# A change to a kernel

A Trainium2 kernel in raw Bass. Each change is traced through the code before it is run; then its result is given, and at the end why.

## The inputs

From the reference program:

~~~python
kernel_name = 'mk_adj_preln_d4_adj_r2_9d6167'
~~~

The reference program's inputs, by name, type and shape:

~~~text
x: float32 [4096, 128]
adj: float32 [4096, 4096]
L0_gnn_t: float32 [1]
L0_gnn_alpha: float32 [1]
L0_gnn_W: float32 [128, 128]
L0_gnn_b: float32 [128]
L1_gnn_ff0_w: float32 [2, 128, 128]
L1_gnn_ff1_w: float32 [2, 128, 128]
L1_gnn_attn_w: float32 [2, 256]
L1_gnn_g1: float32 [128]
L1_gnn_b1: float32 [128]
L1_gnn_g2: float32 [128]
L1_gnn_b2: float32 [128]
L2_gnn_cmt_weight: float32 [4096]
L2_gnn_W: float32 [128, 128]
L2_gnn_a: float32 [256]
~~~

## The kernel

This version passes the check below. Parts that the changes do not touch are left out, as marked.

~~~python
from contextlib import ExitStack
import concourse.bass as bass
from concourse import mybir
P = 128
ALU = mybir.AluOpType
ACT = mybir.ActivationFunctionType
F32 = mybir.dt.float32
U8 = mybir.dt.uint8
AX_X = mybir.AxisListType.X
EPS = 1e-5
class Steps:
    def __init__(self, eng, sem):
        self.eng, self.sem, self.done, self.extra = eng, sem, 0, None
    def mark(self, ins):
        ins.then_inc(self.sem, 1)
        self.done += 1
    def wait(self):
        self.eng.wait_ge(self.sem, self.done if self.extra is None else self.extra + self.done)
    def then(self, ins):
        self.mark(ins)
        self.wait()
    def enter(self, turn, per_turn):
        self.start, self.per_turn, self.extra = self.done, per_turn, turn * per_turn
    def leave(self, turns):
        assert self.done - self.start == self.per_turn, (self.done - self.start, self.per_turn)
        self.done, self.extra = self.start + self.per_turn * turns, None
def graph_layers(nc, x, adj, adj_t, diag, alpha, w0_t, bias0, ff0, ff0_t, ff1_t, attn, g1, b1, g2, b2,
                 w2, w2_t, a2, out, inputs1):
    N, D = x.shape
    T = N // P
    Q = 4
    S = T // Q
    QC = S * P
    DW = D + 1
    PW = D + 4
    HEADS = 2
    BANK = 512
    NB = (S + 2) // 3
    STREAM = 4
    FIRST = 8
    DEEP = 32
    LATE = 2
    EB = 3
    WEIGHTS = 15
    WARM = 38
    with ExitStack() as ctx:
        def sb(name, shape, dt=F32):
            return ctx.enter_context(nc.sbuf_tensor(name, shape, dt))
        def sem(name):
            return ctx.enter_context(nc.semaphore(name))
        mask = sb("mask", [P, T * N], U8)
        X = sb("X", [P, T, D])
        G = sb("G", [P, 2, T, DW])
        ring = sb("ring", [P, 5, QC])
        U = sb("U", [P, S * DW])
        V = sb("V", [P, S, D])
        ident = sb("ident", [P, P])
# ... lines 58 to 66 left out
        scale = sb("scale", [P, S])
        shift = sb("shift", [P, S])
# ... lines 69 to 72 left out
        dsub = sb("dsub", [P, T])
        R = ring[:, 0, :]
        E = [ring[:, 1 + i, :] for i in range(EB)]
        spare = ring[:, 4, :]
        w0T = spare[:, 0:D]
# ... lines 78 to 81 left out
        ff0raw = [spare[:, o + (1 + h) * D:o + (2 + h) * D] for h in range(HEADS)]
        w2raw = spare[:, o + 3 * D:o + 4 * D]
# ... lines 84 to 88 left out
        U3 = U[:, :].rearrange("p (s d) -> p s d", d=DW)
        flat = U[:, 0:S * D]
        g1c, b1c, g2c, b2c, alphac, restc, top, bigc, wbias, vbias = [cols[:, i:i + 1] for i in range(10)]
        twice, apart, squares = [parts[:, i, :] for i in range(3)]
        attnc = cols[:, 10:16]
# ... lines 94 to 99 left out
        acc = ctx.enter_context(nc.psum_tensor("acc", [P, NB, BANK], F32))
        turn = ctx.enter_context(nc.psum_tensor("turn", [P, 2 * BANK], F32))
        mix = ctx.enter_context(nc.psum_tensor("mix", [P, NB, BANK], F32))
        mixed = mix[:, 0:2, :].rearrange("p b c -> p (b c)")
        mixed3 = mixed.rearrange("p (s d) -> p s d", d=D)
        one = mix[:, 2, 0:P]
        SLOPE = {1: 0.01, 2: 0.01, 3: 0.2}
        rank = {1: score1[:, :, 0], 2: score1[:, :, 1], 3: score2[:, :, 0]}
        row = {1: score1[:, :, 2], 2: score1[:, :, 3], 3: score2[:, :, 1]}
        EARLY = T - S
# ... lines 110 to 113 left out
        x_first, rest_normal = sem("x_first"), sem("rest_normal")
        x_loaded = [sem(f"x_loaded{q}") for q in range(Q)]
        w0_loaded, weights_loaded, w2_loaded = sem("w0_loaded"), sem("weights_loaded"), sem("w2_loaded")
        saved, back, stored = sem("saved"), sem("back"), sem("stored")
        last_made = sem("last_made")
        slot_loaded = [sem(f"slot_loaded{i}") for i in range(STREAM)]
        deep_loaded = [sem(f"deep_loaded{i}") for i in range(DEEP)]
        first_loaded = [sem(f"first_loaded{i}") for i in range(FIRST)]
        consts_made, ident_zero, dve_step = sem("consts_made"), sem("ident_zero"), sem("dve_step")
        qv_summed, qv_placed, qv2_placed = sem("qv_summed"), sem("qv_placed"), sem("qv2_placed")
        f_var, f_dev, f_scale, f_norm = sem("f_var"), sem("f_dev"), sem("f_scale"), sem("f_norm")
        f2_var, f2_dev, f2_scale, f2_in = sem("f2_var"), sem("f2_dev"), sem("f2_scale"), sem("f2_in")
        f_turned, f_wide, f_projected, f_placed = sem("f_turned"), sem("f_wide"), sem("f_projected"), sem("f_placed")
        top_placed, top_spread, bias_made, row_shifted = sem("top_placed"), sem("top_spread"), sem("bias_made"), sem("row_shifted")
        rq_shifted, fix_made = sem("rq_shifted"), sem("fix_made")
        v_made, w_made, r_made = sem("v_made"), sem("w_made"), sem("r_made")
        g_scaled = [sem(f"g_scaled{part}") for part in range(Q)]
        half_summed, mean_ready, mean_spread, mean_kept = sem("half_summed"), sem("mean_ready"), sem("mean_spread"), sem("mean_kept")
        fall_made, fold_made, fixed_v, fixed_w = sem("fall_made"), sem("fold_made"), sem("fixed_v"), sem("fixed_w")
        acc_paused = [sem(f"acc_paused{b}") for b in range(NB - 1)]
        acc_scaled = sem("acc_scaled")
        rq_ready, rows_spread, rows_kept = sem("rq_ready"), sem("rows_spread"), sem("rows_kept")
        mask_made, slot_used, e_made, e_used, deep_used = sem("mask_made"), sem("slot_used"), sem("e_made"), sem("e_used"), sem("deep_used")
        acc_summed = [sem(f"acc_summed{b}") for b in range(NB)]
        acc_taken = sem("acc_taken")
        own_made = sem("own_made")
# ... lines 140 to 144 left out
        block = ctx.enter_context(nc.Block())
        def fixed(v):
            return isinstance(v, int)
        def span(t, start, n):
            return t[:, start:start + n] if fixed(start) else t[:, bass.ds(start, n)]
        def blocks(t, q, n=S, at=0):
            return span(t, q * S + at, n)
        def width(b):
            return min(3, S - 3 * b)
        def last_of(q):
            return fixed(q) and q == Q - 1
        def tile0(q, k):
            return ring[:, k % STREAM, :] if last_of(q) else stream0[:, k % FIRST, :]
        def loaded0(q, k):
            if last_of(q):
                return slot_loaded[k % STREAM], (k // STREAM + 1) * 16
            return first_loaded[k % FIRST], (q * (T // FIRST) + k // FIRST + 1) * 16
        def quarters(eng, first, last, body, steps=None, per_turn=0):
            with eng.Fori(first, last + 1) as q:
                if steps:
                    steps.enter(q - first if first else q, per_turn)
                body(q)
            if steps:
                steps.leave(last + 1 - first)
        def wait(eng, signal, count):
            if not fixed(count) or count > 0:
                eng.wait_ge(signal, count)
        @block.sync
        def _(sp):
            def load_x(t, n, loaded):
                sp.dma_start(X[:, t:t + n, :], x[t * P:(t + n) * P, :].rearrange("(s p) d -> p s d", p=P)).then_inc(loaded, 16)
            def layer0(q, some=range(T)):
                L = STREAM if last_of(q) else FIRST
# ... lines 178 to 188 left out
            def layer3(q):
                for k in range(T):
                    if not fixed(q):
                        if k == T - 1:
                            sp.wait_ge(acc_summed[NB - 1], q + 4 * Q)
                        else:
                            sp.wait_ge(deep_used, (q - 1) * (T - 1) + k + 1)
                    sp.dma_start(stream3[:, k, :], span(adj[k * P:(k + 1) * P, :], q * QC, QC)).then_inc(deep_loaded[k], 16)
# ... lines 197 to 210 left out
            def bring_back(q):
                if fixed(q):
                    sp.wait_ge(post_done, 2 * Q)
                else:
                    sp.wait_ge(f_turned, q + 3 * Q)
                sp.dma_start(V[:, :, :].rearrange("p s d -> p (s d)"), span(inputs1, q * QC, QC)).then_inc(back, 16)
# ... lines 217 to 244 left out
        def _(pe):
            def products(n, k, lhs, g, done, fix, some=range(S)):
                for s in some:
                    b = s // 3
                    if fix and k == EARLY and s % 3 == 0:
                        pe.wait_ge(acc_scaled, fix * NB - NB + b + 1)
                    if k == 0 and s % 3 == 0:
                        wait(pe, acc_taken, n * NB - NB + b + 1 if not (fixed(n) and n == 0) else 0)
                    mm = pe.matmul(acc[:, b, (s % 3) * DW:(s % 3) * DW + DW], lhs[:, s * P:(s + 1) * P], g,
                                   start=(k == 0 and s % 3 == 0), stop=(k == T - 1), skip_group_check=True)
                    if k == T - 1 and (s % 3 == 2 or s == S - 1):
                        mm.then_inc(acc_summed[b], 1)
                    elif s == S - 1:
                        mm.then_inc(done, 1)
                    elif fix and k == EARLY - 1 and s % 3 == 2:
                        mm.then_inc(acc_paused[b], 1)
            def spread(col, dst):
                return pe.transpose(dst, col.broadcast_to([P, P]), ident[:, :])
            def turn_v():
                for s in range(S):
                    mm = pe.transpose(turn[:, s * P:(s + 1) * P], V[:, s, :], ident[:, :])
                return mm
            def feed(p, weights, wide, spreads, posts):
                def turned():
                    pe.wait_ge(f_norm, p + 1)
                    if fixed(p) and p == 0:
                        pe.wait_ge(rest_normal, 1)
                    wait(pe, rows_kept, spreads)
                    turn_v().then_inc(f_turned, 1)
                def project():
                    pe.wait_ge(f_wide, p + 1)
                    if fixed(p) and p == 2 * Q:
                        pe.wait_ge(bias_made, late_top[2])
                    wait(pe, f_placed, p)
                    wait(pe, post_done, posts)
                    for s in range(S):
                        mm = pe.matmul(mix[:, s // 3, (s % 3) * PW:(s % 3) * PW + wide],
                                       U[:, s * P:(s + 1) * P], weights, start=True, stop=True,
                                       skip_group_check=True)
                    mm.then_inc(f_projected, 1)
                return turned, project
            def post1(j, spreads, feeds):
                def turned():
                    pe.wait_ge(n_norm, j + 1)
                    pe.wait_ge(rows_kept, spreads)
                    turn_v().then_inc(n_turned, 1)
                def apply(h):
                    pe.wait_ge(n_wide, j + 1)
                    pe.wait_ge(f_placed, feeds)
                    for s in range(S):
                        mm = pe.matmul(mixed[:, s * P:(s + 1) * P], U[:, s * P:(s + 1) * P], ff1T[:, h, :],
                                       start=True, stop=True, skip_group_check=True)
                    mm.then_inc(ff_done, 1)
                return turned, apply
            def spread_top(i):
                pe.wait_ge(top_placed, i)
                spread(top, one).then_inc(top_spread, 1)
            def spread_rows(m, feeds=0):
                wait(pe, f_wide, feeds)
                pe.wait_ge(rq_ready, m + 1)
                wait(pe, rows_kept, m)
                for s in range(S):
                    mm = spread(rq[:, s:s + 1], turn[:, s * P:(s + 1) * P])
                mm.then_inc(rows_spread, 1)
            def run(h, q, hooks):
                n = q + h * Q
                for k in range(T):
                    if h == 0:
                        pe.wait_ge(*loaded0(q, k))
                        if fixed(q) and q == 0 and k % S == 0:
                            pe.wait_ge(f_placed, k // S + 1)
                        lhs, used = tile0(q, k), slot_used
                    elif h == 4:
                        pe.wait_ge(deep_loaded[k % DEEP], (q * (T // DEEP) + k // DEEP + 1) * 16)
                        if fixed(q) and q == 0 and k % S == 0:
                            pe.wait_ge(f_norm, 4 * Q + k // S + 1)
                        lhs, used = stream3[:, k % DEEP, :], deep_used
                    else:
                        pe.wait_ge(e_made, (n - Q) * T + k + 1)
                        if fixed(q) and q == 0 and k % S == 0:
                            if h == 2:
                                pe.wait_ge(f_placed, 2 * Q + k // S + 1)
                            else:
                                pe.wait_ge(g_scaled[k // S], fixes[h])
                        lhs, used = E[k % EB], e_used
                        if k == 0 and h != 2 and not (fixed(q) and q == 0):
                            pe.wait_ge(fixed_v, fixes[h])
                    products(n, k, lhs, G[:, h % 2, k, :], used, fixes[h] if h in fixes and fixed(q) and q == 0 else 0)
                    if k in hooks:
                        hooks[k]()
            pe.wait_ge(consts_made, 1)
            for i in range(WARM):
                pe.transpose(one, ident[:, :], ident[:, :])
            pe.wait_ge(w0_loaded, 16)
            own = [feed(p, w0T, D, 0, 0) for p in range(Q)]
            own[0][0]()
            own[0][1]()
            def scores_behind_projections():
                pe.wait_ge(weights_loaded, 16 * WEIGHTS)
                pe.wait_ge(f_placed, Q)
                for h, raw in enumerate(ff0raw + [w2raw]):
                    mm = pe.matmul(one[:, 2 * h:2 * h + 2], raw, attnc[:, 2 * h:2 * h + 2], start=True, stop=True,
                                   skip_group_check=True)
                mm.then_inc(qv_summed, 1)
            run(0, 0, {2: own[1][0], 4: own[1][1], 10: own[2][0], 13: own[2][1], 18: own[3][0], 21: own[3][1],
                       28: scores_behind_projections})
            def stage0(q, more={}):
                turned, project = feed(Q + q - 1, proj1, PW, 0, q)
                run(0, q, {19: turned, 22: project} | more)
            pe.wait_ge(qv_placed, 1)
            quarters(pe, 1, Q - 2, stage0)
            stage0(Q - 1, {25: lambda: spread_top(early_top[1]), 28: lambda: spread_rows(0)})
            def stage1(q):
                m = q + kept_rows[1]
                first = fixed(q) and q == 0
                turned, project = feed(q + 2 * Q, ff0T1, D, m, q + Q)
                if first:
                    own = feed(2 * Q - 1, proj1, PW, 1, Q)
                    hooks = {17: own[0], 18: own[1], 19: lambda: spread_top(late_top[1]), 21: lambda: spread_rows(1),
                             25: lambda: spread_top(late_top[2]), 26: turned, 28: lambda: spread_rows(m, 2 * Q + 1), 29: project}
                else:
                    rows_turned, apply = post1(q - 1, m, q + 2 * Q)
                    hooks = {12: rows_turned, 14: lambda: apply(0), 23: turned, 26: project, 27: lambda: spread_rows(m, q + 2 * Q + 1)}
                run(1, q, hooks)
# ... lines 369 to 388 left out
            def spread_mean():
                pe.wait_ge(mean_ready, 1)
                pe.wait_ge(f_placed, 4 * Q)
                pe.matmul(mixed[:, 0:D], hmean.broadcast_to([P, P]), proj2[:, 0:D], start=True, stop=True)\
                    .then_inc(mean_spread, 1)
# ... lines 394 to 398 left out
            def stage3(q):
                run(3, q, {28: lambda: spread_rows(q + kept_rows[3])})
# ... lines 401 to 409 left out
        def _(act):
            def settle():
                act.copy(seen, ident[:, 0:1])
            def ready(func):
                act.activation(warm[func], ident[:, 0:1], func)
            def normalise(dst, src, mul, add, func, done, n=S):
                for s in range(n):
                    ins = act.activation(dst(s), src(s), func, bias=add(s), scale=mul(s))
                if done is not None:
                    ins.then_inc(done, 1)
            def local(t):
                return lambda s: t[:, s:s + 1]
            def of_v(s):
                return V[:, s, :]
            def deviation(got, n, done):
                act.wait_ge(got, n)
                act.activation(dev[:, :], var[:, :], ACT.Sqrt).then_inc(done, 1)
            def widen(got, n, done, scale_=None, bias_=None, halves=None):
                act.wait_ge(got, n)
                for c in range(2):
                    src, dst = turn[:, c * BANK:(c + 1) * BANK], U[:, c * BANK:(c + 1) * BANK]
                    if halves is not None:
                        ins = act.activation(dst, src, ACT.Identity, accum_out=hpart[c])
                    elif scale_ is not None:
                        ins = act.activation(dst, src, ACT.Identity, bias=bias_, scale=scale_)
                    else:
                        ins = act.copy(dst, src)
                ins.then_inc(done, 1)
            def feed(h, p, q, between=(), ahead=None):
                def of_x(s):
                    return blocks(X, q, 1, s)[:, 0, :]
                if h == 2:
                    act.wait_ge(rows_kept, 1)
                    def known(i):
                        return lambda s: blocks(norms[:, i, :], q, 1, s)
                    settle()
                    normalise(of_v, of_x, known(0), known(1), ACT.Relu, f2_in)
                    act.wait_ge(f2_in, q + Q + 1)
                    normalise(of_v, of_v, known(2), known(3), ACT.Identity, f_norm)
                else:
                    deviation(f_var, p - Q + 1 if h > 2 else p + 1, f_dev)
                    act.wait_ge(f_scale, p - Q + 1 if h > 2 else p + 1)
                    settle()
                    if h == 4:
                        normalise(lambda s: blocks(G[:, 0, :, :], q, 1, s)[:, 0, 0:D], of_x, local(scale), local(shift),
                                  ACT.Relu, f_norm)
                        return
                    normalise(of_v, of_x, local(scale), local(shift), ACT.Relu, f2_in if h == 1 else f_norm,
                              S // 2 if fixed(p) and p == 0 else S)
                    if h == 1:
                        deviation(f2_var, q + 1, f2_dev)
                        act.wait_ge(f2_scale, q + 1)
                        normalise(of_v, of_v, local(scale), local(shift), ACT.Identity, f_norm)
                if ahead is not None:
                    ahead()
                if h in (1, 2):
                    widen(f_turned, p + 1, f_wide, g1c, b1c)
                elif h == 3:
                    wait(act, half_summed, 0 if fixed(q) and q == 0 else q * 1)
                    widen(f_turned, p + 1, f_wide, halves=True)
                else:
                    widen(f_turned, p + 1, f_wide)
                for step in between:
                    step()
                act.wait_ge(f_projected, p + 1)
                if h == 2:
                    act.wait_ge(v_made, late_top[2])
                    settle()
                    normalise(lambda s: blocks(G[:, 0, :, :], q, 1, s)[:, 0, 0:D],
                              lambda s: mix[:, s // 3, (s % 3) * PW:(s % 3) * PW + D],
                              lambda s: blocks(G[:, 0, :, :], q, 1, s)[:, 0, D:D + 1], lambda s: 0.0, ACT.Copy, f_placed)
                    return
                for b in range(NB):
                    c = width(b)
                    got = mix[:, b, 0:c * PW].rearrange("p (s d) -> p s d", d=PW)
                    ins = act.copy(blocks(G[:, h % 2, :, :], q, c, 3 * b)[:, :, 0:D], got[:, :, 0:D])
                    if h == 1:
                        ins = act.copy(blocks(score1, q, c, 3 * b), got[:, :, D:D + 4])
                    if h == 3:
                        ins = act.copy(blocks(score2, q, c, 3 * b), got[:, :, D:D + 2])
                ins.then_inc(f_placed, 1)
            def early_exponentials(h):
                s_ = SLOPE[h]
                act.wait_ge(bias_made, early_top[h])
                act.activation(G[:, h % 2, 0:EARLY, D], rank[h][:, 0:EARLY], ACT.Exp, bias=vbias, scale=s_).then_inc(v_made, 1)
                act.activation(rank[h][:, 0:EARLY], rank[h][:, 0:EARLY], ACT.Exp, bias=wbias, scale=1.0 - s_).then_inc(w_made, 1)
                act.wait_ge(rq_shifted, fixes[h])
                act.activation(rq[:, :], rq[:, :], ACT.Exp, scale=-(1.0 - s_)).then_inc(rq_ready, 1)
            def exponentials(h):
                s_ = SLOPE[h]
                lo = EARLY if h in fixes else 0
                act.wait_ge(bias_made, late_top[h])
                act.activation(G[:, h % 2, lo:T, D], rank[h][:, lo:T], ACT.Exp, bias=vbias, scale=s_).then_inc(v_made, 1)
                act.activation(rank[h][:, lo:T], rank[h][:, lo:T], ACT.Exp, bias=wbias, scale=1.0 - s_).then_inc(w_made, 1)
                act.wait_ge(row_shifted, h)
                act.activation(row[h], row[h], ACT.Exp, scale=-(1.0 - s_)).then_inc(r_made, 1)
            def late_rows(h):
                s_ = SLOPE[h]
# ... lines 508 to 516 left out
            def scale_g(h, part):
                act.wait_ge(v_made, early_top[h])
                for j in range(part * S, (part + 1) * S):
                    g = G[:, h % 2, j, :]
                    ins = act.activation(g[:, 0:D], g[:, 0:D], ACT.Copy, scale=g[:, D:D + 1])
                ins.then_inc(g_scaled[part], 1)
            def put_right(h):
                act.wait_ge(fix_made, fixes[h])
                act.activation(rank[h][:, 0:EARLY], rank[h][:, 0:EARLY], ACT.Copy, scale=wfix).then_inc(fixed_w, 1)
                act.wait_ge(e_used, (h - 1) * Q * (T - 1) + EARLY)
                for c in range(Q - 1):
                    g = G[:, h % 2, c * S:(c + 1) * S, :]
                    ins = act.activation(g, g, ACT.Copy, scale=vfix)
                ins.then_inc(fixed_v, 1)
            def rows_columns(m, h, q):
                if fixed(q) and q == 0:
                    act.wait_ge(r_made, h)
                wait(act, rows_spread, m)
                act.copy(rq[:, :], blocks(row[h], q)).then_inc(rq_ready, 1)
            def rows_out():
                act.copy(R[:, 0:BANK], turn[:, 0:BANK])
                act.copy(R[:, BANK:2 * BANK], turn[:, BANK:2 * BANK]).then_inc(rows_kept, 1)
            def rows_copy(h, q):
                act.wait_ge(rows_spread, q + kept_rows[h])
                act.wait_ge(e_made, (q + (h - 1) * Q) * T)
                rows_out()
            def next_columns(h, q):
                rows_columns(q + kept_rows[h] - 1, h, q)
            def divide(i, lonely=None):
                act.wait_ge(inv_ready, i + 1)
                settle()
                if lonely is not None:
                    normalise(of_v, lambda s: lonely, local(zero), lambda s: 0.0, ACT.Copy, None)
                normalise(lambda s: U3[:, s, 0:D], lambda s: U3[:, s, 0:D], local(inv), lambda s: 0.0, ACT.Copy, divided)
                ready(ACT.Sqrt)
            def layer_input(q):
                settle()
                normalise(of_v, lambda s: blocks(X, q, 1, s)[:, 0, :],
                          lambda s: blocks(norms[:, 0, :], q, 1, s), lambda s: blocks(norms[:, 1, :], q, 1, s),
                          ACT.Relu, input_made)
                act.wait_ge(input_made, q + 1)
                act.dma_start(span(inputs1, q * QC, QC), V[:, :, :].rearrange("p s d -> p (s d)")).then_inc(saved, 16)
            def take(n):
                wait(act, post_done, n)
                for b in range(NB):
                    w = width(b) * DW
                    act.wait_ge(acc_summed[b], n + 1)
                    act.copy(U[:, b * 3 * DW:b * 3 * DW + w], acc[:, b, 0:w]).then_inc(acc_taken, 1)
            def post1(h, q, beside=()):
                j = q + h * Q
                take(j + Q)
                ready(ACT.Sqrt)
                for step in beside:
                    step()
                deviation(n_var, j + 1, n_dev)
                act.wait_ge(n_scale, j + 1)
                if h == 0:
                    act.wait_ge(saved, 16 * (q + 1) if fixed(q) else q * 16 + 16)
                    settle()
                normalise(of_v, lambda s: U3[:, s, 0:D], local(scale), local(shift), ACT.Identity, n_norm)
                act.wait_ge(n_norm, j + 1)
                widen(n_turned, j + 1, n_wide, g2c, b2c)
                ready(ACT.Exp)
                act.wait_ge(ff_done, j + 1)
                act.activation(V[:, :, :], mixed3, ACT.Exp)
                act.activation(mixed3, mixed3, ACT.Relu).then_inc(exp_made, 1)
                if h == 0:
                    act.wait_ge(elu_made, q + 1)
                    act.activation(V[:, :, :], V[:, :, :], ACT.Copy, bias=-1.0, scale=1.0 / HEADS).then_inc(half_made, 1)
                    act.wait_ge(post_done, j + Q + 1)
                else:
                    ready(ACT.Sqrt)
            act.wait_ge(consts_made, 1)
            ready(ACT.Sqrt)
            act.wait_ge(x_first, 16)
            for q in range(Q):
                act.wait_ge(x_loaded[q], 16)
                feed(0, q, q)
            def post0(q):
                act.wait_ge(f_turned, q + Q)
                settle()
                act.activation(V[:, :, :], blocks(G[:, 0, :, :], q)[:, :, 0:D], ACT.Copy, scale=restc).then_inc(own_made, 1)
                take(q)
                divide(q)
            def stage0(q):
                post0(q - 1)
                act.wait_ge(post_done, q)
                feed(1, q - 1 + Q, q - 1)
            act.wait_ge(weights_loaded, 16 * WEIGHTS)
            act.wait_ge(qv_placed, 1)
            quarters(act, 1, Q - 1, stage0)
            early_exponentials(1)
            act.wait_ge(rows_spread, 1)
            act.wait_ge(slot_used, (Q - 1) * (T - 1) + T - STREAM + 1)
            act.wait_ge(mask_made, (Q - 1) * T + T - STREAM + 1)
            rows_out()
            post0(Q - 1)
            scale_g(1, 2)
            act.wait_ge(post_done, Q)
            feed(1, 2 * Q - 1, Q - 1, [lambda: ready(ACT.Exp)])
# ... lines 617 to 620 left out
            def stage1(q, following):
                next_columns(*following)
                post1(0, q - 1)
                feed(2, q + 2 * Q, q, [lambda: layer_input(q), lambda: rows_copy(*following)])
# ... lines 625 to 629 left out
            def stage2(q, between, beside=()):
                post1(1, q - 1, beside)
                act.wait_ge(post_done, q + 2 * Q)
                feed(3, q - 1 + 3 * Q, q - 1, between)
            def stage2_rows(q):
                next_columns(2, q + 1)
                stage2(q, [lambda: rows_copy(2, q + 1)])
# ... lines 637 to 647 left out
            def stage3(q, rows=True):
                n = q - 1 + 3 * Q
                if rows:
                    next_columns(3, q + 1)
                take(n)
                divide(q - 1 + Q, mean2)
                act.wait_ge(post_done, q + 3 * Q)
                feed(4, q - 1 + 4 * Q, q - 1)
                if rows:
                    rows_copy(3, q + 1)
# ... lines 658 to 661 left out
            def store(q):
                take(q + 4 * Q)
                act.wait_ge(post_done, q + 4 * Q + 1)
                act.dma_start(span(out.rearrange("(t p) d -> p t d", p=P), q * S, S), V[:, :, :]).then_inc(stored, 16)
# ... lines 666 to 668 left out
        def _(dve):
# ... lines 670 to 674 left out
            def wide(t):
                return t[:, :].unsqueeze(2).broadcast_to([P, S, D])
            def statistics(src, made):
                def half():
                    for s in range(S // 2):
                        dve.bn_stats(stats[:, s, :], src(s))
# ... lines 681 to 703 left out
            def feed(h, p, q):
                c = p - Q + 1 if h > 2 else p + 1
                def first_scales():
                    wait(dve, f_norm, p)
                    scales(f_dev, c, f_scale, keep=(0, q) if h == 1 else None)
                def input_ready():
                    dve.wait_ge(f2_in, q + 1)
                def second_scales():
                    scales(f2_dev, q + 1, f2_scale, keep=(2, q))
                def halves():
                    dve.wait_ge(f_wide, p + 1)
                    wait(dve, half_summed, 0 if fixed(q) and q == 0 else q * 1)
                    dve.scalar_tensor_tensor(hmean, hpart[0], hpart[1], hmean, ALU.add, ALU.add).then_inc(half_summed, 1)
                steps = statistics(lambda s: blocks(X, q, 1, s)[:, 0, :], f_var) + [first_scales]
                if h == 1:
                    half, rest = statistics(of_v, f2_var)
                    steps += [lambda: (input_ready(), half()), rest, second_scales]
                if h == 3:
                    steps += [halves]
                return steps
            def of_v(s):
                return V[:, s, :]
            def early_of(h):
                def first():
                    dve.wait_ge(f_placed, (2 * Q if h == 1 else 4 * Q) - 1)
                    dve.reduce_max(top, rank[h][:, 0:EARLY], AX_X).then_inc(top_placed, 1)
                def second():
                    i = early_top[h]
                    dve.wait_ge(top_spread, i)
                    wait(dve, w_made, i - 1)
                    st.then(dve.reduce_max(first_top, one, AX_X))
                    biases(h, first_top)
                    wait(dve, rows_spread, kept_rows[h] - 2)
                    dve.tensor_scalar(rq[:, :], row[h][:, 0:S], first_top, 0.0, ALU.add, ALU.max).then_inc(rq_shifted, 1)
                return [first, second]
            def biases(h, largest):
                dve.tensor_scalar(vbias, largest, -SLOPE[h], None, ALU.mult)
                dve.tensor_scalar(wbias, largest, -(1.0 - SLOPE[h]), None, ALU.mult).then_inc(bias_made, 1)
            def top_of(h):
                late = h in fixes
                def first():
                    dve.wait_ge(f_placed, 2 * Q if h < 3 else 4 * Q)
                    dve.reduce_max(top, rank[h][:, EARLY if late else 0:T], AX_X).then_inc(top_placed, 1)
# ... lines 747 to 777 left out
            def scale_g(h, part):
                if part == 0:
                    dve.wait_ge(v_made, early_top[h])
                elif part == Q - 1:
                    dve.wait_ge(v_made, late_top[h])
                gp = G[:, h % 2, part * S:(part + 1) * S, :]
                v = gp[:, :, D:D + 1].broadcast_to([P, S, D])
                dve.tensor_tensor(gp[:, :, 0:D], gp[:, :, 0:D], v, ALU.mult).then_inc(g_scaled[part], 1)
            def run(h, q, hooks):
                m = q + (h - 1) * Q
                early = fixed(q) and q == 0 and h in fixes
                dve.wait_ge(rows_kept, q + kept_rows[h] - (1 if early else 0))
                if early:
                    dve.wait_ge(w_made, early_top[h])
                elif fixed(q) and q == 0:
                    dve.wait_ge(w_made, late_top[h])
                elif h in fixes:
                    dve.wait_ge(fixed_w, fixes[h])
                for k in range(T):
                    if early and k == EARLY:
                        dve.wait_ge(rows_kept, kept_rows[h])
                        dve.wait_ge(w_made, late_top[h])
                    if k >= EB:
                        dve.wait_ge(e_used, m * (T - 1) + k - EB + 1)
                    elif fixed(q) and m == 0:
                        if k == 0:
                            dve.wait_ge(mask_made, Q * T)
                        if k < EB - 1:
                            dve.wait_ge(slot_used, Q * (T - 1) - 1 + k)
                        else:
                            dve.wait_ge(acc_summed[NB - 1], Q)
                    elif k == 0:
                        wait(dve, e_used, m * (T - 1))
                    elif k == 1:
                        dve.wait_ge(acc_summed[NB - 1], m + Q)
                    dve.scalar_tensor_tensor(E[k % EB], R, rank[h][:, k:k + 1], span(mask, (q * T + k) * QC, QC),
                                             ALU.max, ALU.mult).then_inc(e_made, 1)
                    if k in hooks:
                        hooks[k]()
            def diagonal(q, s):
                return span(mask, q * ((T + S) * QC) + s * (QC + P), P)
            def at(ks, steps):
                assert len(ks) == len(steps)
                return dict(zip(ks, steps))
            for i in range(2):
                dve.memset(G[:, i, :, D], 1.0)
            st.mark(dve.memset(hmean, 0.0))
            own = [feed(0, p, p) for p in range(Q)]
            dve.wait_ge(x_first, 16)
            own[0][0]()
            dve.wait_ge(x_loaded[0], 16)
            own[0][1]()
            own[0][2]()
            dve.wait_ge(f_scale, 1)
            for s in range(S // 2, S):
                ins = dve.tensor_scalar(V[:, s, :], X[:, s, :], scale[:, s:s + 1], shift[:, s:s + 1], ALU.mult, ALU.add)
            st.then(ins)
            dve.tensor_scalar(V[:, S // 2:, :], V[:, S // 2:, :], 0.0, None, ALU.max).then_inc(rest_normal, 1)
            def own_feed(q):
                return [lambda: (dve.wait_ge(x_loaded[q], 16), own[q][0]())] + own[q][1:]
            def masks(q, hooks):
                if fixed(q) and q == Q - 1:
                    dve.wait_ge(acc_summed[NB - 1], Q - 1)
                    dve.wait_ge(mask_made, (Q - 1) * T)
                for k in range(T):
                    dve.wait_ge(*loaded0(q, k))
                    dve.tensor_scalar(span(mask, (q * T + k) * QC, QC), tile0(q, k), 0.0, None,
                                      ALU.is_gt).then_inc(mask_made, 1)
                    if k in hooks:
                        hooks[k]()
            def prepare():
                dve.wait_ge(weights_loaded, 16 * WEIGHTS)
                dve.tensor_scalar(restc, alphac, -1.0, 1.0, ALU.mult, ALU.add)
                st.mark(dve.tensor_scalar(dsub[:, :], dsub[:, :], 0.0, -1.0, ALU.is_gt, ALU.add))
                dve.wait_ge(qv_summed, 1)
                st.then(dve.tensor_copy(qv, one[:, 0:6]))
                for c, i in enumerate((1, 3, 0, 2)):
                    ins = dve.tensor_copy(proj1[:, D + c:D + c + 1], qv[:, i:i + 1])
                ins.then_inc(qv_placed, 1)
            masks(0, at([0, 1, 2, 6, 7, 9, 14, 15, 17], own_feed(1) + own_feed(2) + own_feed(3)))
            prepare()
            dve.wait_ge(consts_made, 1)
            def post0(q):
                def divisors():
                    dve.wait_ge(acc_taken, (q + 1) * NB)
                    st.then(dve.tensor_scalar(inv[:, :], Ud, alphac, restc, ALU.mult, ALU.add))
                    st.then(dve.tensor_scalar(zero[:, :], inv[:, :], 0.0, None, ALU.is_equal))
                    st.then(dve.tensor_tensor(inv[:, :], inv[:, :], zero[:, :], ALU.add))
                    st.mark(dve.reciprocal(inv[:, :], inv[:, :]))
                    st.then(dve.tensor_scalar(zero[:, :], zero[:, :], -1.0, 1.0, ALU.mult, ALU.add))
                    st.mark(dve.tensor_tensor(inv[:, :], inv[:, :], zero[:, :], ALU.mult))
                def own_part():
                    st.wait()
                    dve.wait_ge(own_made, q + 1)
                    dve.scalar_tensor_tensor(Uf, Uf, alphac, V3, ALU.mult, ALU.add).then_inc(inv_ready, 1)
                def bias():
                    dve.wait_ge(divided, q + 1)
                    st.then(dve.tensor_tensor(Uf, Uf, bias0_b.unsqueeze(1).broadcast_to([P, S, D]), ALU.add))
                def add():
                    dve.scalar_tensor_tensor(blocks(X, q), Uf, 0.0, blocks(X, q), ALU.max, ALU.add)\
                        .then_inc(post_done, 1)
                    dve.wait_ge(post_done, q + 1)
                def self_loops():
                    dve.wait_ge(mask_made, (q + 1) * T)
                    for s in range(S):
                        ins = dve.tensor_tensor(diagonal(q, s), diagonal(q, s), ident[:, :], ALU.max)
                    st.mark(ins)
                return [divisors, own_part, bias, add, self_loops]
            def stage0(q, more={}):
                post, fed = post0(q - 1), feed(1, q - 1 + Q, q - 1)
                masks(q, at([2, 3, 5, 6, 18, 7, 8, 10, 12, 13, 15], post + fed) | more)
            quarters(dve, 1, Q - 2, stage0, st, STAGE0)
            early = early_of(1)
            stage0(Q - 1, {26: early[0], 28: early[1], 30: lambda: scale_g(1, 0), 31: lambda: scale_g(1, 1)})
            def post1(h, q):
                j = q + h * Q
                n = j + Q
                def divisors():
                    dve.wait_ge(acc_taken, (n + 1) * NB)
                    st.mark(dve.reciprocal(inv[:, :], Ud))
                def residual():
                    if h == 0:
                        dve.wait_ge(input_made, q + 1)
                    else:
                        dve.wait_ge(back, 16 * (q + 1))
                    st.wait()
                    for s in range(S):
                        ins = dve.scalar_tensor_tensor(U3[:, s, 0:D], U3[:, s, 0:D], inv[:, s:s + 1], V[:, s, :], ALU.mult, ALU.add)
                    st.then(ins)
                def scal():
                    if h == 0:
                        dve.wait_ge(f_norm, q + 2 * Q + 1)
                    else:
                        dve.wait_ge(f_norm, q + 3 * Q)
                    scales(n_dev, j + 1, n_scale)
                def elu():
                    dve.wait_ge(exp_made, j + 1)
                    ins = dve.scalar_tensor_tensor(V3, V3, 1.0, mixed3, ALU.min, ALU.add)
                    if h == 0:
                        ins.then_inc(elu_made, 1)
                    else:
                        st.mark(ins)
                def add():
                    if h == 0:
                        dve.wait_ge(half_made, q + 1)
                        ins = dve.tensor_tensor(blocks(X, q), blocks(X, q), V3, ALU.add)
                    else:
                        st.wait()
                        ins = dve.scalar_tensor_tensor(blocks(X, q), V3, 1.0 / HEADS, blocks(X, q), ALU.mult, ALU.add)
                    ins.then_inc(post_done, 1)
                    dve.wait_ge(post_done, n + 1)
                def own_pattern():
                    dve.wait_ge(e_made, (n - Q + 1) * T)
                    for s in range(S):
                        ins = dve.scalar_tensor_tensor(diagonal(q, s), ident[:, :], blocks(dsub, q, 1, s),
                                                       diagonal(q, s), ALU.mult, ALU.add)
                    st.mark(ins)
                steps = [divisors, residual] + statistics(lambda s: U3[:, s, 0:D], n_var) + [scal, elu, add]
                return steps if h == 0 else steps + [own_pattern]
            def late_steps(h):
                first, second = top_of(h)
                return [lambda: (first(), second()), lambda: scale_g(h, Q - 1), lambda: scale_sums(h)]
# ... lines 940 to 947 left out
            def stage2(q, more={}):
                run(2, q, at([1, 4, 6, 8, 10, 16, 18, 13, 19, 21, 23, 28],
                             post1(1, q - 1) + feed(3, q - 1 + 3 * Q, q - 1)) | more)
# ... lines 951 to 953 left out
            def mean_of_all():
                dve.wait_ge(half_summed, Q)
                dve.tensor_scalar(hmean, hmean, 1.0 / N, None, ALU.mult).then_inc(mean_ready, 1)
            def keep_mean():
                dve.wait_ge(mean_spread, 1)
                dve.tensor_copy(mean2, mixed[:, 0:D]).then_inc(mean_kept, 1)
# ... lines 960 to 964 left out
                def divisors():
                    dve.wait_ge(acc_taken, (q + 3 * Q + 1) * NB)
                    st.then(dve.tensor_scalar(zero[:, :], Ud, 0.0, None, ALU.is_equal))
                    st.then(dve.tensor_tensor(inv[:, :], Ud, zero[:, :], ALU.add))
                    dve.reciprocal(inv[:, :], inv[:, :]).then_inc(inv_ready, 1)
                def sum_():
                    dve.wait_ge(divided, q + Q + 1)
                    st.then(dve.tensor_tensor(Uf, Uf, V3, ALU.add))
                def add():
                    dve.scalar_tensor_tensor(blocks(X, q), Uf, 0.0, blocks(X, q), ALU.max, ALU.add)\
                        .then_inc(post_done, 1)
                    dve.wait_ge(post_done, q + 3 * Q + 1)
                return [divisors, sum_, add]
            def stage3(q):
                run(3, q, at([1, 6, 8, 11, 14, 17], post2(q - 1) + feed(4, q - 1 + 4 * Q, q - 1)))
# ... lines 980 to 1010 left out
def kernel(**inputs):
# ... lines 1012 to 1026 left out
    for name, a in given.items():
        a = np.ascontiguousarray(a)
        arrays[f"in_{name}"] = a
        args.append(nc.dram_tensor(f"in_{name}", a.shape, mybir.dt.from_np(a.dtype), kind="ExternalInput").ap())
    args.append(nc.dram_tensor("out_x", g["x"].shape, F32, kind="ExternalOutput").ap())
    args.append(nc.dram_tensor("inputs1", (P, g["x"].size // P), F32, kind="Internal").ap())
# ... lines 1033 to 1036 left out
~~~

## The check

Each version is built for the chip and then run in the instruction-level simulator with its race detector on. The run must end, and the outputs must be finite and agree with the reference within bounds. A version can fail by a data race, a semaphore race, a deadlock, NaN or inf, wrong values, a read of memory that it has not written, or a refusal by the build. The simulator fills memory that was never written with NaN and refuses most reads of bytes that still belong to an earlier tile.

## Change 1, to the kernel above

~~~diff
--- before.py
+++ after.py
@@ -123,6 +123,7 @@
         qv_summed, qv_placed, qv2_placed = sem("qv_summed"), sem("qv_placed"), sem("qv2_placed")
         f_var, f_dev, f_scale, f_norm = sem("f_var"), sem("f_dev"), sem("f_scale"), sem("f_norm")
         f2_var, f2_dev, f2_scale, f2_in = sem("f2_var"), sem("f2_dev"), sem("f2_scale"), sem("f2_in")
+        s_turned, s_wide, s_projected = sem("s_turned"), sem("s_wide"), sem("s_projected")
         f_turned, f_wide, f_projected, f_placed = sem("f_turned"), sem("f_wide"), sem("f_projected"), sem("f_placed")
         top_placed, top_spread, bias_made, row_shifted = sem("top_placed"), sem("top_spread"), sem("bias_made"), sem("row_shifted")
         rq_shifted, fix_made = sem("rq_shifted"), sem("fix_made")
@@ -264,11 +265,27 @@
                 for s in range(S):
                     mm = pe.transpose(turn[:, s * P:(s + 1) * P], V[:, s, :], ident[:, :])
                 return mm
+            def raw(p):
+                def turned():
+                    pe.wait_ge(f_norm, p + 1)
+                    for s in range(S):
+                        mm = pe.transpose(turn[:, s * P:(s + 1) * P], G[:, 0, p * S + s, 0:D], ident[:, :])
+                    mm.then_inc(f_turned, 1)
+                return [turned, feed(p, w0T, D, 0, 0)[1]]
+            def sums_turned():
+                pe.wait_ge(acc_taken, NB)
+                for s in range(S):
+                    mm = pe.transpose(turn[:, s * P:(s + 1) * P], U3[:, s, 0:D], ident[:, :])
+                mm.then_inc(s_turned, 1)
+            def sums_projected():
+                pe.wait_ge(s_wide, 1)
+                pe.wait_ge(f_placed, Q)
+                for s in range(S):
+                    mm = pe.matmul(mixed[:, s * P:(s + 1) * P], V[:, s, :], w0T, start=True, stop=True, skip_group_check=True)
+                mm.then_inc(s_projected, 1)
             def feed(p, weights, wide, spreads, posts):
                 def turned():
                     pe.wait_ge(f_norm, p + 1)
-                    if fixed(p) and p == 0:
-                        pe.wait_ge(rest_normal, 1)
                     wait(pe, rows_kept, spreads)
                     turn_v().then_inc(f_turned, 1)
                 def project():
@@ -312,6 +329,10 @@
                     if h == 0:
                         pe.wait_ge(*loaded0(q, k))
                         if fixed(q) and q == 0 and k % S == 0:
+                            pe.wait_ge(f_norm, k // S + 1)
+                        if fixed(q) and q == 0 and k == S // 2:
+                            pe.wait_ge(rest_normal, 1)
+                        if fixed(q) and q == 1 and k % S == 0:
                             pe.wait_ge(f_placed, k // S + 1)
                         lhs, used = tile0(q, k), slot_used
                     elif h == 4:
@@ -335,24 +356,22 @@
             pe.wait_ge(consts_made, 1)
             for i in range(WARM):
                 pe.transpose(one, ident[:, :], ident[:, :])
-            pe.wait_ge(w0_loaded, 16)
-            own = [feed(p, w0T, D, 0, 0) for p in range(Q)]
-            own[0][0]()
-            own[0][1]()
+            own = [raw(p) for p in range(Q)]
             def scores_behind_projections():
                 pe.wait_ge(weights_loaded, 16 * WEIGHTS)
-                pe.wait_ge(f_placed, Q)
+                pe.wait_ge(f_placed, Q - 1)
                 for h, raw in enumerate(ff0raw + [w2raw]):
                     mm = pe.matmul(one[:, 2 * h:2 * h + 2], raw, attnc[:, 2 * h:2 * h + 2], start=True, stop=True,
                                    skip_group_check=True)
                 mm.then_inc(qv_summed, 1)
-            run(0, 0, {2: own[1][0], 4: own[1][1], 10: own[2][0], 13: own[2][1], 18: own[3][0], 21: own[3][1],
-                       28: scores_behind_projections})
+            run(0, 0, {4: own[0][0], 6: lambda: (pe.wait_ge(w0_loaded, 16), own[0][1]()), 11: own[1][0], 13: own[1][1],
+                       19: own[2][0], 21: own[2][1], 27: own[3][0], 28: scores_behind_projections, 29: own[3][1]})
             def stage0(q, more={}):
                 turned, project = feed(Q + q - 1, proj1, PW, 0, q)
                 run(0, q, {19: turned, 22: project} | more)
             pe.wait_ge(qv_placed, 1)
-            quarters(pe, 1, Q - 2, stage0)
+            stage0(1, {2: sums_turned, 4: sums_projected})
+            quarters(pe, 2, Q - 2, stage0)
             stage0(Q - 1, {25: lambda: spread_top(early_top[1]), 28: lambda: spread_rows(0)})
             def stage1(q):
                 m = q + kept_rows[1]
@@ -450,12 +469,11 @@
                     deviation(f_var, p - Q + 1 if h > 2 else p + 1, f_dev)
                     act.wait_ge(f_scale, p - Q + 1 if h > 2 else p + 1)
                     settle()
-                    if h == 4:
+                    if h in (0, 4):
                         normalise(lambda s: blocks(G[:, 0, :, :], q, 1, s)[:, 0, 0:D], of_x, local(scale), local(shift),
-                                  ACT.Relu, f_norm)
+                                  ACT.Relu, f_norm, S // 2 if fixed(p) and p == 0 else S)
                         return
-                    normalise(of_v, of_x, local(scale), local(shift), ACT.Relu, f2_in if h == 1 else f_norm,
-                              S // 2 if fixed(p) and p == 0 else S)
+                    normalise(of_v, of_x, local(scale), local(shift), ACT.Relu, f2_in if h == 1 else f_norm)
                     if h == 1:
                         deviation(f2_var, q + 1, f2_dev)
                         act.wait_ge(f2_scale, q + 1)
@@ -464,11 +482,9 @@
                     ahead()
                 if h in (1, 2):
                     widen(f_turned, p + 1, f_wide, g1c, b1c)
-                elif h == 3:
+                else:
                     wait(act, half_summed, 0 if fixed(q) and q == 0 else q * 1)
                     widen(f_turned, p + 1, f_wide, halves=True)
-                else:
-                    widen(f_turned, p + 1, f_wide)
                 for step in between:
                     step()
                 act.wait_ge(f_projected, p + 1)
@@ -589,22 +605,51 @@
             act.wait_ge(consts_made, 1)
             ready(ACT.Sqrt)
             act.wait_ge(x_first, 16)
+            def project(p):
+                act.wait_ge(f_projected, p + 1)
+                if p < Q - 1:
+                    act.wait_ge(slot_used, S * (p + 1))
+                else:
+                    take(0)
+                for b in range(NB):
+                    c = width(b)
+                    ins = act.copy(blocks(G[:, 0, :, :], p, c, 3 * b)[:, :, 0:D],
+                                   mix[:, b, 0:c * PW].rearrange("p (s d) -> p s d", d=PW)[:, :, 0:D])
+                ins.then_inc(f_placed, 1)
             for q in range(Q):
                 act.wait_ge(x_loaded[q], 16)
                 feed(0, q, q)
+                if q > 0:
+                    widen(f_turned, q, f_wide)
+                    project(q - 1)
+            widen(f_turned, Q, f_wide)
             def post0(q):
                 act.wait_ge(f_turned, q + Q)
                 settle()
                 act.activation(V[:, :, :], blocks(G[:, 0, :, :], q)[:, :, 0:D], ACT.Copy, scale=restc).then_inc(own_made, 1)
-                take(q)
+                if not fixed(q) or q > 0:
+                    take(q)
                 divide(q)
+            def sums_projected():
+                act.wait_ge(s_turned, 1)
+                for c in range(2):
+                    half = slice(c * S // 2, (c + 1) * S // 2)
+                    ins = act.copy(V[:, half, :], turn[:, c * BANK:(c + 1) * BANK].rearrange("p (s d) -> p s d", d=P))
+                ins.then_inc(s_wide, 1)
+                act.wait_ge(s_projected, 1)
+                for c in range(2):
+                    half = slice(c * S // 2, (c + 1) * S // 2)
+                    act.copy(U3[:, half, 0:D], mixed3[:, half, :])
             def stage0(q):
                 post0(q - 1)
                 act.wait_ge(post_done, q)
                 feed(1, q - 1 + Q, q - 1)
+            project(Q - 1)
             act.wait_ge(weights_loaded, 16 * WEIGHTS)
             act.wait_ge(qv_placed, 1)
-            quarters(act, 1, Q - 1, stage0)
+            sums_projected()
+            stage0(1)
+            quarters(act, 2, Q - 1, stage0)
             early_exponentials(1)
             act.wait_ge(rows_spread, 1)
             act.wait_ge(slot_used, (Q - 1) * (T - 1) + T - STREAM + 1)
@@ -830,9 +875,9 @@
             own[0][2]()
             dve.wait_ge(f_scale, 1)
             for s in range(S // 2, S):
-                ins = dve.tensor_scalar(V[:, s, :], X[:, s, :], scale[:, s:s + 1], shift[:, s:s + 1], ALU.mult, ALU.add)
+                ins = dve.tensor_scalar(G[:, 0, s, 0:D], X[:, s, :], scale[:, s:s + 1], shift[:, s:s + 1], ALU.mult, ALU.add)
             st.then(ins)
-            dve.tensor_scalar(V[:, S // 2:, :], V[:, S // 2:, :], 0.0, None, ALU.max).then_inc(rest_normal, 1)
+            dve.tensor_scalar(G[:, 0, S // 2:S, 0:D], G[:, 0, S // 2:S, 0:D], 0.0, None, ALU.max).then_inc(rest_normal, 1)
             def own_feed(q):
                 return [lambda: (dve.wait_ge(x_loaded[q], 16), own[q][0]())] + own[q][1:]
             def masks(q, hooks):
@@ -885,8 +930,12 @@
                 return [divisors, own_part, bias, add, self_loops]
             def stage0(q, more={}):
                 post, fed = post0(q - 1), feed(1, q - 1 + Q, q - 1)
-                masks(q, at([2, 3, 5, 6, 18, 7, 8, 10, 12, 13, 15], post + fed) | more)
-            quarters(dve, 1, Q - 2, stage0, st, STAGE0)
+                if fixed(q) and q == 1:
+                    masks(q, at([2, 6, 7, 8, 18, 9, 10, 12, 14, 15, 16], post + fed))
+                else:
+                    masks(q, at([2, 3, 5, 6, 18, 7, 8, 10, 12, 13, 15], post + fed) | more)
+            stage0(1)
+            quarters(dve, 2, Q - 2, stage0, st, STAGE0)
             early = early_of(1)
             stage0(Q - 1, {26: early[0], 28: early[1], 30: lambda: scale_g(1, 0), 31: lambda: scale_g(1, 1)})
             def post1(h, q):
~~~

### Trace

1. Hunks in order.
   - Semaphores `s_turned, s_wide, s_projected` are added.
   - PE gains `raw(p)` (transposes `G[:, 0, p*S+s, 0:D]` into `turn`), `sums_turned` (`U3` into `turn`) and `sums_projected` (`V` and `w0T` into `mixed`, mix banks 0 and 1). `feed.turned` loses its `rest_normal` wait.
   - PE `run` for h=0: quarter 0 waits `f_norm` and `rest_normal`; quarter 1 waits `f_placed`.
   - PE prologue: block 0's projection moves into the hooks of `run(0, 0)`, and those of blocks 1 to 3 get later hook positions. The scores wait `f_placed, Q - 1` at k=28, and `own[3][1]` runs at k=29. Quarter 1 leaves the loop.
   - ACT `feed` for h=0 writes `G` and returns. The widen branch for other h is merged.
   - ACT gains `project(p)` and `sums_projected`; `post0(0)` skips `take`.
   - DVE writes its half of block 0 to `G` instead of `V`. Quarter 1 gets its own hook positions.

2. Sizes. `DEEP = 32` and `T // DEEP` point to T=32, with S=8, D=128, QC=1024, NB=3, DW=129, PW=132. `mix` is three banks, and `one = mix[:, 2, 0:P]` is columns 0..127 of its bank 2. Turn and `mixed` each hold 8*128=1024 fp32, two banks, so the new outputs fit.

3. Who writes raw G before quarter 0 reads it? Block 0: ACT writes s=0..3 and increments `f_norm`; DVE writes s=4..7 and increments `rest_normal`. PE waits `f_norm >= 1` at k=0 and `rest_normal` at k=4. Hook 4, `own[0][0]`, comes after that wait, so the dropped wait in `feed.turned` is covered. Blocks 1 to 3 wait `f_norm` 2, 3, 4 at k=8, 16, 24. Closed.

4. Can ACT overwrite raw G while quarter 0 still reads it? `project(p)` waits `slot_used, S * (p + 1)`. PE increments it at s=7 of each k<31, so 8, 16 and 24 mean k=7, 15 and 23 are done. For p=3 it calls `take(0)`, which waits every `acc_summed[b] >= 1`, set at k=31. The transposes of the block precede `f_projected`, which is waited too. Closed.

5. Does the prologue deadlock?
   - Hook 4 turns block 0 (`f_turned` 1). ACT finishes `feed(0,1,1)` and widens (`f_wide` 1); hook 6 projects. `project(0)` waits for slot_used 8, which needs only k=7.
   - DVE's scales for p=2 at mask 9 need `f_dev` 3, which ACT gives after `project(0)`. Hook 13 needs `f_wide` 2, after that feed. PE at k=8 needs `f_norm` 2, already set.
   - DVE's scales for p=3 at mask 17 need ACT past `project(1)`, with slot_used 16 and hook 13 done. Hook 21 needs `f_wide` 3, which follows.
   - Hook 28 needs `f_placed` 3: f_projected 3 (hook 21) and slot_used 24. Hook 29 needs `f_wide` 4, after hook 27.
   
   No cycle is found in the printed waits. `layer0` is partly left out and its lines are not changed.

6. Are `turn` and `U` reused safely? Hook 11 writes `turn` after hook 6 waited `f_wide` 1, and likewise for 19 and 27. ACT writes `U` for block p+1 after `project(p)` waited `f_projected`. `take(0)` overwrites `U` only after f_projected 4. Closed.

7. Are `mix` writes ordered against all readers? `project` for p waits `f_placed, p`, so ACT's copies of the previous block are done. In quarter 0 the other reader is DVE, in `prepare`: `dve.wait_ge(qv_summed, 1)` followed by `st.then(dve.tensor_copy(qv, one[:, 0:6]))`.
   - Hook 28 writes `one[:, 2*h:2*h+2]`, bank 2 columns 0..5, and increments `qv_summed`.
   - Hook 29, `own[3][1]`, is `feed(3, w0T, D, 0, 0)[1]`. For s=6 it writes `mix[:, 2, 0:128]`, covering columns 0..5, on all 128 partitions.
   
   Before the change, all four projections preceded the scores (`f_placed, Q`), and the next projection came after `pe.wait_ge(qv_placed, 1)`. Now one projection falls between the scores and that wait.

8. Does anything order hook 29 after DVE's copy? Its waits are `f_wide` 4 (ACT, from f_turned 4), `f_placed` 3 and, for posts=0, none. `f_wide` 4 derives from hook 27, issued ahead of the scores. DVE increments only `qv_placed` after the copy, and PE waits on it after `run(0, 0)`. PE k=29 waits only its loaded tile. In the other direction, DVE waits only `qv_summed`, raised before hook 29. So the PE write and the DVE read of bank 2, columns 0..5, have no order. DVE reaches `prepare` after mask 31 and `weights_loaded`, which makes the write likely to land first and replace the scores. The Trainium skill's PSUM page also says a TensorE write and a VectorE access to one bank and quadrant at once raise a collision; here even the bytes coincide.

9. Remaining places. `sums_turned` waits `acc_taken, NB`, so `U3` is written. ACT's V copy waits `s_turned`, PE reads V after `s_wide`, and ACT reads `mixed3` after `s_projected`. `sums_projected` on PE waits `f_placed, Q`, so block 3's copies out of mix are done. DVE's `own_part` touches `Uf` only after `own_made`, which ACT issues after its U3 copies. All operands lie in SBUF or PSUM where their engine may reach them. DVE calls `stage0(1)` outside the loop, where `st.done` counts on without `enter`. Nothing earlier than step 8 appears.

10. Weighing. The fault is the unordered pair on `one`: PE's projection of block 3 against DVE's copy of the scores. It holds on every schedule, because no semaphore path exists either way. Wrong `qv` would follow, but a race detector meets the pair itself first. Deadlock and stale G close at the waits in steps 3 to 5. The forecast is a data race on mix bank 2 late in quarter 0.

Verdict before the run: it fails with a data race (chance of passing: 4 in 100).

### Result

The version failed with a data race.

~~~text
PsumBankConflict: PSUM bank conflict (core 0): PE WRITE(mix) and the earlier DVE READ(mix) both use PSUM bank 7, partitions 0-31, and nothing orders them: the earlier instruction is DVE instruction #111 and engine PE is only synchronized with DVE instructions through #98.
Prior Instruction I-7924 : DVE TensorCopy wait:S[qv_summed]>=1 out=[dt.float32@cols_set+16:[[32, 128], [1, 6]]] in=[dt.float32@mix_set+1024:[[1536, 128], [1, 6]]]  update:S[dve_step]++1
Current Instruction I-1163 :  PE Matmult out=[dt.float32@mix_set+1024:[[1536, 128], [1, 128]]] in=[dt.float32@ring_set+4096:[[5120, 128], [1, 128]], dt.float32@U_set+768:[[1032, 128], [1, 128]]] start_tensor_calc=True stop_tensor_calc=True tile_size=(128, 128) tile_position=(0, 0) 
~~~

## Trying a fix

Step 8 found it. DVE instruction #111, waiting `qv_summed`, reads six columns at `mix_set+1024`, bank 7 of the core; hook 29's s=6 projection writes 128 columns there. PE is synchronized with DVE only through #98. `own[3][1]` must first wait `qv_placed`.

~~~diff
--- before.py
+++ after.py
@@ -366,5 +366,6 @@
                 mm.then_inc(qv_summed, 1)
             run(0, 0, {4: own[0][0], 6: lambda: (pe.wait_ge(w0_loaded, 16), own[0][1]()), 11: own[1][0], 13: own[1][1],
-                       19: own[2][0], 21: own[2][1], 27: own[3][0], 28: scores_behind_projections, 29: own[3][1]})
+                       19: own[2][0], 21: own[2][1], 27: own[3][0], 28: scores_behind_projections,
+                       29: lambda: (pe.wait_ge(qv_placed, 1), own[3][1]())})
             def stage0(q, more={}):
                 turned, project = feed(Q + q - 1, proj1, PW, 0, q)
~~~

`qv_placed` follows the copy out of `one`, so the projection is ordered behind it. DVE needs mask 31, `weights_loaded` and hook 28's `qv_summed`; its feed hooks end at 17 and need no later PE work. Tile 31 likely needs only slot use up to k=23, so no cycle is expected. The main risk is a second fault in quarter 1 or in left-out loads, though the printed waits on `U`, `V`, `turn` and `mixed` close. Chance of passing: 84 in 100.

The patched version passed the check.

The run confirms that the `qv_placed` wait orders block 3's projection behind the copy and that the check now ends without deadlock; the patched version was not run on a chip. The patch cures the fault. It gives up the overlap of that projection, and of k=30 and 31, with DVE's last masks. The scores could instead follow `run(0, 0)` behind `f_placed, Q`. Tile 31's slot use remains a guess at left-out `layer0`.

## Why change 1 failed

The rule is the one on the Trainium skill's PSUM page: two engines on one bank and quadrant need ordering. Before the change, all four projections preceded the scores, and `pe.wait_ge(qv_placed, 1)` held back the next projection until DVE had its copy. By that page the results on a chip could be wrong too: an overlap raises `PSUM_COLLISION` and spoils data, and a write landing before the read replaces the scores (not run).

The trace in hindsight. The forecast of the trace was right. Steps 7 and 8 decided it.

Step 8's "DVE increments only `qv_placed` after the copy" is false: the copy itself increments `dve_step`, as the message shows, but PE has no printed wait on that between hooks 28 and 29. Step 8's guess that the write is "likely to land first" is not borne out: the message names the DVE read as the earlier access. Step 10's "Wrong `qv` would follow" therefore does not hold for that order.

The no-deadlock finding of step 5 rests partly on left-out `layer0` and `scales`. The failing run settled only that it got as far as this pair. The patched version ran to the end and passed, with one more wait at hook 29, so no second fault stood behind this one in the check.

To carry over. When an access to a shared PSUM bank is moved across a wait or across another access, list every access of another engine to the same bank and quadrant, reads and writes alike, and find the wait that orders each pair. Here the `qv_placed` wait had to precede the next projection, not merely the next quarter.
